# A change to a kernel

A Trainium2 kernel in Tile for eight cores. Each change is traced through the code before it is run; then its result is given, and at the end why.

## The inputs

From the reference program:

~~~python
kernel_name = 'mk_prb_d1_jaxref_r8_7be27f'
_drawn_inputs = setup_float32
def setup_float32(seed: int=0):
    np.random.seed(seed)
    _w = jnp.asarray
    def _L0_attn_setup():
        import jax, jax.numpy as jnp
        import numpy as np
        N, L, D_IN, H, HD, D_OUT = (4, 256, 128, 16, 64, 128)
        DIM = H * HD
        key = jax.random.key(0)
        ks = jax.random.split(key, 5)
        s_in = 1.0 / np.sqrt(D_IN)
        s_d = 1.0 / np.sqrt(DIM)
        return {'data': jax.random.normal(ks[0], (N, L, D_IN), jnp.float32), 'W_qkv': jax.random.uniform(ks[1], (D_IN, 3 * DIM), jnp.float32, -s_in, s_in), 'b_qkv': jax.random.uniform(ks[2], (3 * DIM,), jnp.float32, -s_in, s_in), 'W_out': jax.random.uniform(ks[3], (DIM, D_OUT), jnp.float32, -s_d, s_d), 'b_out': jax.random.uniform(ks[4], (D_OUT,), jnp.float32, -s_d, s_d)}
    _L0_attn_in = _L0_attn_setup()
    def _L0_ffn_setup():
        import jax, jax.numpy as jnp
        import numpy as np
        from jax import lax
        T, B, I, M, O = (32, 64, 128, 128, 128)
        def _xavier(key, shape):
            fan_out, fan_in = shape
            limit = float(np.sqrt(6.0 / (fan_in + fan_out)))
            return jax.random.uniform(key, shape, jnp.float32, -limit, limit)
        key = jax.random.key(0)
        ks = jax.random.split(key, 9)
        x = jax.random.normal(ks[0], (T, B, I), jnp.float32)
        return {'x': x, 'wf': _xavier(ks[1], (M, I)), 'uf': _xavier(ks[2], (M, M)), 'bf': jnp.zeros((M,), jnp.float32), 'wi': _xavier(ks[3], (M, I)), 'ui': _xavier(ks[4], (M, M)), 'bi': jnp.zeros((M,), jnp.float32), 'wc': _xavier(ks[5], (M, I)), 'uc': _xavier(ks[6], (M, M)), 'bc': jnp.zeros((M,), jnp.float32), 'wo': _xavier(ks[7], (O, I)), 'uo': _xavier(ks[8], (O, M)), 'bo': jnp.zeros((O,), jnp.float32), 'in_c': jnp.zeros((M,), jnp.float32)}
    _L0_ffn_in = _L0_ffn_setup()
    _d = {'L0_attn_data': _L0_attn_in['data'], 'L0_attn_W_qkv': _L0_attn_in['W_qkv'], 'L0_attn_b_qkv': _L0_attn_in['b_qkv'], 'L0_attn_W_out': _L0_attn_in['W_out'], 'L0_attn_b_out': _L0_attn_in['b_out'], 'L0_ffn_wf': _L0_ffn_in['wf'], 'L0_ffn_uf': _L0_ffn_in['uf'], 'L0_ffn_bf': _L0_ffn_in['bf'], 'L0_ffn_wi': _L0_ffn_in['wi'], 'L0_ffn_ui': _L0_ffn_in['ui'], 'L0_ffn_bi': _L0_ffn_in['bi'], 'L0_ffn_wc': _L0_ffn_in['wc'], 'L0_ffn_uc': _L0_ffn_in['uc'], 'L0_ffn_bc': _L0_ffn_in['bc'], 'L0_ffn_wo': _L0_ffn_in['wo'], 'L0_ffn_uo': _L0_ffn_in['uo'], 'L0_ffn_bo': _L0_ffn_in['bo'], 'L0_ffn_in_c': _L0_ffn_in['in_c']}
    _x0 = _d['L0_attn_data']
    _d['L0_attn_data'] = jax.random.normal(jax.random.fold_in(jax.random.key(0), 1), (8, 512, 128), dtype=_x0.dtype)
    del _x0
    return _d
def setup_float32(seed=0):
    import zlib
    import numpy as np
    out = dict(_drawn_inputs(seed))
    spreads = {'L0_ffn_bf': (0.0, 0.736),
     'L0_ffn_bi': (0.0, 0.698),
     'L0_ffn_bc': (0.0, 0.1),
     'L0_ffn_bo': (0.0, 0.1),
     'L0_ffn_in_c': (0.0, 0.8)}
    factors = {'L0_attn_W_qkv': 3.775, 'L0_attn_b_out': 3.666}
    for name, (base, spread) in spreads.items():
        noise = np.random.default_rng([zlib.crc32(name.encode()), seed]).standard_normal(out[name].shape)
        drawn = base * np.exp(spread * noise) if base else spread * noise
        out[name] = jnp.asarray(drawn.astype(out[name].dtype))
    for name, factor in factors.items():
        out[name] = (out[name] * factor).astype(out[name].dtype)
    return out
def setup_inputs():
    return {k: jnp.asarray(v).astype(jnp.bfloat16) for k, v in setup_float32(0).items()}
~~~

## The kernel

This version passes the check below.

~~~python
from contextlib import ExitStack
import concourse.bass as bass
from concourse import mybir
from concourse.masks import make_identity
from concourse.replica_groups import get_cc_xor_peer_info
AF = mybir.ActivationFunctionType
ALU = mybir.AluOpType
BF = mybir.dt.bfloat16
F32 = mybir.dt.float32
ET = mybir.EngineType
PSUM = bass.MemoryType.PSUM
ALL8 = [list(range(8))]
NP = 8
def input_shard_spec():
    return {"L0_attn_data": (("core_a", "core_b", "hbm"), None, None)}
def kernel(tc, ins, outs):
    nc = tc.nc
    full = lambda h: h[tuple(slice(None) for _ in h.shape)]
    ins = {k: full(v) for k, v in ins.items()}
    out = full(outs[0])
    with ExitStack() as es:
        cp = es.enter_context(tc.tile_pool(name="const", bufs=1))
        wp = es.enter_context(tc.tile_pool(name="work", bufs=2))
        ppool = es.enter_context(tc.tile_pool(name="pp", bufs=4))
        ps_s = es.enter_context(tc.tile_pool(name="ps_s", bufs=2, space=PSUM))
        ps_pv = es.enter_context(tc.tile_pool(name="ps_pv", bufs=1, space=PSUM))
        ps_y = es.enter_context(tc.tile_pool(name="ps_y", bufs=1, space=PSUM))
        ps_m = es.enter_context(tc.tile_pool(name="ps_m", bufs=2, space=PSUM))
        xl = cp.tile([128, 8, 64], BF, name="xl")
        call = cp.tile([128, 8, 64], BF, name="call")
        y_all = [cp.tile([128, 8, 2, 128], BF, name=f"yall{qh}") for qh in range(2)]
        cc = es.enter_context(
            tc.collective(
                replica_groups=ALL8, shared_outs=[xl[:], call[:], y_all[0][:], y_all[1][:]], sems=4
            )
        )
        es.enter_context(
            tc.manual_schedule(engines={ET.PE, ET.Activation, ET.DVE, ET.Pool, ET.SP})
        )
        x_sb = cp.tile([128, 4, 128], BF, name="x_sb")
        w_sb = cp.tile([128, 3072], BF, name="w_sb")
        wout = cp.tile([128, NP, 128], BF, name="wout")
        brow = cp.tile([128, 128], BF, name="brow")
        ffw = cp.tile([128, 8, 128], BF, name="ffw")
        erow = cp.tile([128, 5, 128], BF, name="erow")
        e0 = cp.tile([128, 2, 128], BF, name="e0")
        ident = cp.tile([128, 128], BF, name="ident")
        zz = cp.tile([128, 512], BF, name="zz")
        V = cp.tile([128, 4, 16, 65], BF, name="V")
        eps = cp.tile([128, 1], F32, name="eps")
        xsrc = ins["L0_attn_data"].flatten().rearrange("(p t d) -> p t d", p=128, t=4)
        W = ins["L0_attn_W_qkv"]
        nc.sync.dma_start(x_sb[:, 0:2], xsrc[:, 0:2])
        nc.sync.dma_start(x_sb[:, 2:4], xsrc[:, 2:4])
        w3 = w_sb[:].rearrange("p (k c) -> p k c", k=3)
        W3 = W.rearrange("p (k c) -> p k c", k=3)
        nc.scalar.dma_start(w3[:, :, 0:128], W3[:, :, 0:128])
        nc.vector.memset(zz[:], 0.0)
        nc.vector.memset(brow[:], 0.0)
        nc.vector.memset(eps[:], 1e-5)
        nc.vector.memset(e0[:], 0.0)
        nc.vector.memset(e0[0:1, 0, :], 1.0)
        nc.vector.memset(e0[0:1, 1, :], 0.5)
        nc.vector.memset(erow[:], 0.0)
        nc.vector.memset(V[:, :, :, 64:65], 1.0)
        make_identity(nc, ident[:])
        nc.scalar.preload_act_table(AF.Sqrt)
        nc.sync.dma_start(brow[0:24, :], ins["L0_attn_b_qkv"].rearrange("(r c) -> r c", r=24))
        nc.sync.dma_start(brow[24:25, :], ins["L0_ffn_in_c"].rearrange("(r c) -> r c", r=1))
        nc.sync.dma_start(w3[:, 1, 128:1024], W3[:, 1, 128:1024])
        nc.sync.dma_start(w3[:, 0, 128:1024], W3[:, 0, 128:1024])
        nc.sync.dma_start(w3[:, 2, 128:1024], W3[:, 2, 128:1024])
        for j, n in enumerate(["wf", "wc", "wi", "wo", "uf", "uc", "ui", "uo"]):
            nc.sync.dma_start(ffw[:, j, :], ins["L0_ffn_" + n])
        for j, n in enumerate(["L0_ffn_bf", "L0_ffn_bc", "L0_ffn_bi", "L0_ffn_bo", "L0_attn_b_out"]):
            nc.sync.dma_start(erow[0:1, j, :], ins[n].rearrange("(r c) -> r c", r=1))
        nc.sync.dma_start(wout[:], ins["L0_attn_W_out"].rearrange("(c p) o -> p c o", p=128))
        wq = lambda hp: w_sb[:, hp * 128 : hp * 128 + 128]
        wk = lambda hp: w_sb[:, 1024 + hp * 128 : 1024 + hp * 128 + 128]
        wv = lambda hp: w_sb[:, 2048 + hp * 128 : 2048 + hp * 128 + 128]
        mm = nc.tensor.matmul
        def warm(n, cols=512):
            wu = ps_m.tile([128, 512], F32, name="wu", tag="m")
            for j in range(n):
                mm(wu[:, 0:cols], zz[:, 0:128], zz[:, 0:cols], start=True, stop=True, skip_group_check=True)
        stats = cp.tile([128, 4, 6], F32, name="stats")
        mv = cp.tile([128, 4, 2], F32, name="mv")
        rstd = cp.tile([128, 4], F32, name="rstd")
        sd = cp.tile([128, 4], F32, name="sd")
        xn = cp.tile([128, 4, 128], BF, name="xn")
        xnT = cp.tile([128, 512], BF, name="xnT")
        def ln_stats(h):
            for t in (2 * h, 2 * h + 1):
                nc.vector.bn_stats(stats[:, t, :], x_sb[:, t, :])
            for t in (2 * h, 2 * h + 1):
                nc.vector.bn_aggr(mv[:, t, :], stats[:, t, :])
            sl = slice(2 * h, 2 * h + 2)
            nc.scalar.activation(sd[:, sl], mv[:, sl, 1], AF.Sqrt, bias=eps[:])
        def ln_apply(h):
            sl = slice(2 * h, 2 * h + 2)
            nc.vector.reciprocal(rstd[:, sl], sd[:, sl])
            for t in (2 * h, 2 * h + 1):
                nc.vector.tensor_scalar(
                    xn[:, t, :], x_sb[:, t, :], mv[:, t, 0:1], rstd[:, t : t + 1],
                    op0=ALU.subtract, op1=ALU.mult,
                )
        def ln_transpose(h):
            pt = ps_m.tile([128, 2, 128], BF, name="pt", tag="m")
            for j in range(2):
                nc.tensor.transpose(pt[:, j, :], xn[:, 2 * h + j, :], ident[:])
            nc.vector.tensor_copy(xnT[:, h * 256 : h * 256 + 256], pt[:].rearrange("p a b -> p (a b)"))
        bcol = cp.tile([128, 25], F32, name="bcol")
        KT = [cp.tile([128, 512], BF, name=f"kt{hp}") for hp in range(NP)]
        QT = [cp.tile([128, 512], BF, name=f"qt{hp}") for hp in range(NP)]
        def proj_k(hp):
            ps = ps_m.tile([128, 512], F32, name="pk", tag="m")
            mm(ps[:], wk(hp), xnT[:], start=True, stop=True)
            nc.vector.tensor_scalar(KT[hp][:], ps[:], bcol[:, 8 + hp : 9 + hp], None, op0=ALU.add)
        def proj_q(hp):
            ps = ps_m.tile([128, 512], F32, name="pq", tag="m")
            mm(ps[:], wq(hp), xnT[:], start=True, stop=True)
            nc.vector.tensor_scalar(QT[hp][:], ps[:], bcol[:, hp : hp + 1], None, op0=ALU.add)
        def proj_v(hp):
            ps = ps_m.tile([128, 4, 128], F32, name="pvv", tag="m")
            for t in range(4):
                mm(ps[:, t, :], xnT[:, t * 128 : (t + 1) * 128], wv(hp), start=t == 0, stop=t == 3, skip_group_check=True)
            nc.vector.tensor_copy(
                V[:, :, 2 * hp : 2 * hp + 2, 0:64], ps[:].rearrange("p t (h d) -> p t h d", h=2)
            )
        ffT = cp.tile([128, 8, 128], BF, name="ffT")
        def lstm_weights(half):
            p = ps_m.tile([128, 4, 128], BF, name="pw", tag="m")
            for j in range(4):
                nc.tensor.transpose(p[:, j, :], ffw[:, half * 4 + j, :], ident[:])
            nc.vector.tensor_scalar(
                ffT[:, half * 4 : half * 4 + 4 : 2, :], p[:, 0:4:2, :], 0.5, None, op0=ALU.mult
            )
            nc.vector.tensor_copy(ffT[:, half * 4 + 1 : half * 4 + 4 : 2, :], p[:, 1:4:2, :])
        st = [cp.tile([128, 4, 64], F32, name=f"st{i}") for i in range(2)]
        cbf = [cp.tile([128, 64], BF, name=f"cbf{i}") for i in range(2)]
        def lstm_init():
            nc.gpsimd.tensor_copy(st[0][:, 0, :], bcol[:, 24:25].to_broadcast([128, 64]))
            nc.gpsimd.tensor_copy(cbf[0][:], bcol[:, 24:25].to_broadcast([128, 64]))
        def lstm_gates(n):
            g = ps_m.tile([128, 3, 64], F32, name="g", tag="m")
            for j in range(3):
                mm(g[:, j, :], erow[:, j, :], e0[:, 0 if j == 1 else 1, 0:64], start=j == 0, stop=False, skip_group_check=True)
                mm(g[:, j, :], ffT[:, j, :], xl[:, n, :], start=False, stop=False, skip_group_check=True)
            for j in range(3):
                mm(g[:, j, :], ffT[:, 4 + j, :], cbf[n % 2][:], start=False, stop=j == 2, skip_group_check=True)
            return g
        def lstm_rest(n, g):
            s, s2 = st[n % 2], st[(n + 1) % 2]
            nc.scalar.activation(s[:, 1:4, :], g[:], AF.Tanh)
            nc.gpsimd.tensor_scalar(s[:, 1::2, :], s[:, 1::2, :], 0.5, 0.5, op0=ALU.mult, op1=ALU.add)
            m = wp.tile([128, 2, 64], F32, name="m")
            nc.gpsimd.tensor_tensor(m[:], s[:, 0::2, :], s[:, 1::2, :], op=ALU.mult)
            nc.gpsimd.tensor_tensor(cbf[(n + 1) % 2][:], m[:, 0, :], m[:, 1, :], op=ALU.add)
            if n < 7:
                nc.gpsimd.tensor_tensor(s2[:, 0, :], m[:, 0, :], m[:, 1, :], op=ALU.add)
        h_sb = cp.tile([128, 4, 128], F32, name="h_sb")
        def c_exchange():
            inc = cc.remote_dma_broadcast_einops(
                call[:], cbf[0][:], remote_sem=cc.sems[1], repeat="R p f -> S p R f"
            )
            cc.wait_inc(cc.sems[1], inc, acquire=[call[:]])
        def h_mm():
            ps = ps_m.tile([128, 4, 128], F32, name="hps", tag="m")
            cf = call[:].rearrange("p r f -> p (r f)")
            for t in range(4):
                sl = slice(t * 128, (t + 1) * 128)
                mm(ps[:, t, :], e0[:, 0, :], erow[:, 3, :], start=t == 0, stop=False, skip_group_check=True)
                mm(ps[:, t, :], xnT[:, sl], ffT[:, 3, :], start=False, stop=False, skip_group_check=True)
                mm(ps[:, t, :], cf[:, sl], ffT[:, 7, :], start=False, stop=t == 3, skip_group_check=True)
            return ps
        OT = cp.tile([128, NP, 512], BF, name="OT")
        yac = ps_y.tile([128, 4, 128], F32, name="yac")
        P = {}
        def qk(u, kp):
            hp, qh = u
            s = ps_s.tile([128, 2, 2, 256], F32, name="s")
            for k2 in range(2):
                kt = kp * 2 + k2
                for hd in range(2):
                    pr = slice(hd * 64, hd * 64 + 64)
                    mm(
                        s[:, hd, k2, :], KT[hp][pr, kt * 128 : (kt + 1) * 128],
                        QT[hp][pr, qh * 256 : qh * 256 + 256],
                        start=k2 == 0, stop=k2 == 1, skip_group_check=True,
                    )
            return s
        def exp(u, kp, s):
            p = ppool.tile([128, 2, 2, 256], BF, name="p")
            nc.scalar.activation(p[:], s[:], AF.Exp, scale=0.125)
            P[u, kp] = p
        def pv(u):
            hp, qh = u
            ps = ps_pv.tile([128, 2, 2, 65], F32, name="pvt")
            for kt in range(4):
                for qt in range(2):
                    for hd in range(2):
                        mm(
                            ps[:, qt, hd, :], P[u, kt // 2][:, hd, kt % 2, qt * 128 : (qt + 1) * 128],
                            V[:, kt, hp * 2 + hd, :], start=(kt == 0 and qt == 0 and hd == 0),
                            stop=(kt == 3 and qt == 1 and hd == 1), skip_group_check=True,
                        )
            return ps
        O = {}
        def norm(u, ps):
            rl = wp.tile([128, 2, 2, 1], F32, name="rl")
            nc.vector.reciprocal(rl[:], ps[:, :, :, 64:65])
            o = wp.tile([128, 2, 2, 64], BF, name="o")
            nc.vector.tensor_tensor(o[:], ps[:, :, :, 0:64], rl[:].to_broadcast([128, 2, 2, 64]), op=ALU.mult)
            O[u] = o
        def o_transpose(u):
            hp, qh = u
            pt = ps_m.tile([128, 2, 128], BF, name="pto", tag="m")
            for qt in range(2):
                nc.tensor.transpose(pt[:, qt, :], O[u][:, qt].rearrange("p h d -> p (h d)"), ident[:])
            nc.vector.tensor_scalar(
                OT[:, hp, qh * 256 : qh * 256 + 256], pt[:].rearrange("p a b -> p (a b)"),
                bcol[:, 16 + hp : 17 + hp], None, op0=ALU.add,
            )
        def y_init():
            for t in range(4):
                mm(yac[:, t, :], ident[:], x_sb[:, t, :], start=t == 0, stop=False, skip_group_check=True)
            for t in range(4):
                mm(yac[:, t, :], e0[:, 0, :], erow[:, 4, :], start=False, stop=False, skip_group_check=True)
        def y_part(u, last):
            hp, qh = u
            for qt in range(2):
                t = qh * 2 + qt
                mm(
                    yac[:, t, :], OT[:, hp, t * 128 : (t + 1) * 128], wout[:, hp, :],
                    start=False, stop=last and qt == 1, skip_group_check=True,
                )
        y_sb = [cp.tile([128, 2, 128], BF, name=f"y{qh}") for qh in range(2)]
        def finish(qh):
            sl = slice(qh * 2, qh * 2 + 2)
            nc.vector.tensor_tensor(y_sb[qh][:], yac[:, sl, :], h_sb[:, sl, :], op=ALU.add)
            recv = cc.sems[2 + qh]
            ydst = y_all[qh]
            for arm in tc.SwitchCoreId([ET.Pool], n=256):
                r = arm.logical % 8
                peer = get_cc_xor_peer_info(arm.logical, r, node_id_4=arm.node_id_4)
                cc.remote_dma(
                    ydst[:, r].rearrange("p a b -> p (a b)"), y_sb[qh][:].rearrange("p a b -> p (a b)"),
                    remote_sem=recv, pid=peer.peer_pid, routing_id=peer.peer_routing_id,
                    dma_engine_mask=peer.peer_dma_mask,
                )
                if r == 0:
                    masks = [
                        get_cc_xor_peer_info(arm.logical + j, j, node_id_4=arm.node_id_4).peer_dma_mask
                        for j in range(8)
                    ]
                    cc.wait_inc(recv, sum(bin(m).count("1") for m in masks), acquire=[ydst[:]])
        def store():
            pid = nc.sync.partition_id()
            with tc.If(pid == 0):
                for qh in range(2):
                    nc.sync.dma_start(
                        out.flatten().rearrange("(r p t o) -> p r t o", r=8, p=128, t=4)[:, :, qh * 2 : qh * 2 + 2, :],
                        y_all[qh][:],
                    )
        U = [(hp, qh) for hp in range(6) for qh in range(2)] + [(6, 0), (7, 0), (6, 1), (7, 1)]
        PIECES = {}
        for p in range(6):
            PIECES[2 * p] = [(proj_k, p + 1), (proj_q, p + 1)]
            PIECES[2 * p + 1] = [(proj_v, p + 1)]
        PIECES[11] = [(proj_v, 6), (proj_k, 7)]
        PIECES[12] = [(proj_q, 7), (proj_v, 7)]
        warm(9)
        ln_stats(0)
        ln_apply(0)
        ln_transpose(0)
        ln_stats(1)
        nc.scalar.preload_act_table(AF.Exp)
        ptb = ps_m.tile([128, 128], BF, name="ptb", tag="m")
        nc.tensor.transpose(ptb[:], brow[:], ident[:])
        nc.vector.tensor_copy(bcol[:], ptb[:, 0:25])
        ps0 = ps_m.tile([128, 2, 256], F32, name="ps0", tag="m")
        mm(ps0[:, 0, :], wk(0), xnT[:, 0:256], start=True, stop=False, skip_group_check=True)
        mm(ps0[:, 1, :], wq(0), xnT[:, 0:256], start=False, stop=True, skip_group_check=True)
        nc.vector.tensor_scalar(KT[0][:, 0:256], ps0[:, 0, :], bcol[:, 8:9], None, op0=ALU.add)
        nc.scalar.activation(QT[0][:, 0:256], ps0[:, 1, :], AF.Identity, bias=bcol[:, 0:1])
        ln_apply(1)
        ln_transpose(1)
        s00 = qk(U[0], 0)
        exp(U[0], 0, s00)
        inc = cc.remote_dma_broadcast_einops(
            xl[:], xnT[:].rearrange("p (s f) -> p s f", s=8), remote_sem=cc.sems[0],
            rearrange="R P S F -> S P R F",
        )
        cc.wait_inc(cc.sems[0], inc, acquire=[xl[:]])
        ps1 = ps_m.tile([128, 2, 256], F32, name="ps1", tag="m")
        mm(ps1[:, 0, :], wk(0), xnT[:, 256:512], start=True, stop=False, skip_group_check=True)
        mm(ps1[:, 1, :], wq(0), xnT[:, 256:512], start=False, stop=True, skip_group_check=True)
        nc.vector.tensor_scalar(KT[0][:, 256:512], ps1[:, 0, :], bcol[:, 8:9], None, op0=ALU.add)
        nc.vector.tensor_scalar(QT[0][:, 256:512], ps1[:, 1, :], bcol[:, 0:1], None, op0=ALU.add)
        s01 = qk(U[0], 1)
        exp(U[0], 1, s01)
        proj_v(0)
        lstm_init()
        n_u = len(U)
        step = 0
        hps = None
        for i in range(0, n_u + 2):
            if i > 0 and i < n_u:
                s0 = qk(U[i], 0)
                exp(U[i], 0, s0)
                s1 = qk(U[i], 1)
                if i >= 2 and step < 8:
                    g = lstm_gates(step)
                    lstm_rest(step, g)
                    step += 1
                    if step == 8:
                        c_exchange()
                if i == 12:
                    hps = h_mm()
                exp(U[i], 1, s1)
                if i == 12:
                    nc.scalar.activation(h_sb[:], hps[:], AF.Tanh)
            if i == 0:
                for half in range(2):
                    lstm_weights(half)
            if i == 1:
                y_init()
            if i >= 2:
                o_transpose(U[i - 2])
            for f, p in PIECES.get(i, ()):
                f(p)
            if 1 <= i <= n_u:
                norm(U[i - 1], pv(U[i - 1]))
            if i >= 2:
                y_part(U[i - 2], i - 2 == n_u - 1)
                if U[i - 2] == (7, 0):
                    finish(0)
                if U[i - 2] == (7, 1):
                    finish(1)
        store()
~~~

## The check

Each version is built for the chip and then run in the instruction-level simulator with its race detector on. The run must end, and the outputs must be finite and agree with the reference within bounds. A version can fail by a data race, a semaphore race, a deadlock, NaN or inf, wrong values, a read of memory that it has not written, or a refusal by the build. The simulator fills memory that was never written with NaN and refuses most reads of bytes that still belong to an earlier tile. Tile gives a tile its slot at its first write; tiles of one tag take their slots in the order in which the code first writes them, while other ready work may be reordered; a deadlock over slots is found when the kernel is built.

## Change 1, to the kernel above

~~~diff
--- before.py
+++ after.py
@@ -28,10 +28,10 @@
         ps_m = es.enter_context(tc.tile_pool(name="ps_m", bufs=2, space=PSUM))
         xl = cp.tile([128, 8, 64], BF, name="xl")
         call = cp.tile([128, 8, 64], BF, name="call")
-        y_all = [cp.tile([128, 8, 2, 128], BF, name=f"yall{qh}") for qh in range(2)]
+        y_all = [cp.tile([128 if j == 0 else 64, 8, 2, 128], BF, name=f"yall{j}") for j in range(3)]
         cc = es.enter_context(
             tc.collective(
-                replica_groups=ALL8, shared_outs=[xl[:], call[:], y_all[0][:], y_all[1][:]], sems=4
+                replica_groups=ALL8, shared_outs=[xl[:], call[:]] + [y[:] for y in y_all], sems=5
             )
         )
         es.enter_context(
@@ -48,67 +48,81 @@
         zz = cp.tile([128, 512], BF, name="zz")
         V = cp.tile([128, 4, 16, 65], BF, name="V")
         eps = cp.tile([128, 1], F32, name="eps")
-        xsrc = ins["L0_attn_data"].flatten().rearrange("(p t d) -> p t d", p=128, t=4)
+        X = ins["L0_attn_data"].flatten().rearrange("(l d) -> l d", d=128)
+        xhi = X[256:512, :].rearrange("(t p a) d -> a p t d", t=2, a=2)
         W = ins["L0_attn_W_qkv"]
-        nc.sync.dma_start(x_sb[:, 0:2], xsrc[:, 0:2])
-        nc.sync.dma_start(x_sb[:, 2:4], xsrc[:, 2:4])
         w3 = w_sb[:].rearrange("p (k c) -> p k c", k=3)
         W3 = W.rearrange("p (k c) -> p k c", k=3)
-        nc.scalar.dma_start(w3[:, :, 0:128], W3[:, :, 0:128])
+        gate_names = ["wf", "wc", "wi", "wo", "uf", "uc", "ui", "uo"]
+        nc.sync.dma_start(x_sb[:, 0:2], X[0:256, :].rearrange("(p t) d -> p t d", t=2))
+        nc.scalar.dma_start(x_sb[0:64, 2:4], xhi[0])
+        nc.gpsimd.dma_start(x_sb[64:128, 2:4], xhi[1])
+        nc.sync.dma_start(w3[:, :, 0:256], W3[:, :, 0:256])
+        nc.scalar.preload_act_table(AF.Sqrt)
         nc.vector.memset(zz[:], 0.0)
         nc.vector.memset(brow[:], 0.0)
         nc.vector.memset(eps[:], 1e-5)
+        make_identity(nc, ident[:])
         nc.vector.memset(e0[:], 0.0)
         nc.vector.memset(e0[0:1, 0, :], 1.0)
         nc.vector.memset(e0[0:1, 1, :], 0.5)
         nc.vector.memset(erow[:], 0.0)
-        nc.vector.memset(V[:, :, :, 64:65], 1.0)
-        make_identity(nc, ident[:])
-        nc.scalar.preload_act_table(AF.Sqrt)
+        nc.gpsimd.memset(V[:, :, :, 64:65], 1.0)
         nc.sync.dma_start(brow[0:24, :], ins["L0_attn_b_qkv"].rearrange("(r c) -> r c", r=24))
         nc.sync.dma_start(brow[24:25, :], ins["L0_ffn_in_c"].rearrange("(r c) -> r c", r=1))
-        nc.sync.dma_start(w3[:, 1, 128:1024], W3[:, 1, 128:1024])
-        nc.sync.dma_start(w3[:, 0, 128:1024], W3[:, 0, 128:1024])
-        nc.sync.dma_start(w3[:, 2, 128:1024], W3[:, 2, 128:1024])
-        for j, n in enumerate(["wf", "wc", "wi", "wo", "uf", "uc", "ui", "uo"]):
-            nc.sync.dma_start(ffw[:, j, :], ins["L0_ffn_" + n])
-        for j, n in enumerate(["L0_ffn_bf", "L0_ffn_bc", "L0_ffn_bi", "L0_ffn_bo", "L0_attn_b_out"]):
+        for j in (0, 1, 2):
+            nc.gpsimd.dma_start(ffw[:, j, :], ins["L0_ffn_" + gate_names[j]])
+        for j in (4, 5, 6, 3):
+            nc.sync.dma_start(ffw[:, j, :], ins["L0_ffn_" + gate_names[j]])
+        for j, n in enumerate(["L0_ffn_bf", "L0_ffn_bc", "L0_ffn_bi"]):
             nc.sync.dma_start(erow[0:1, j, :], ins[n].rearrange("(r c) -> r c", r=1))
+        for k in (2, 1, 0):
+            nc.sync.dma_start(w3[:, k, 256:1024], W3[:, k, 256:1024])
+        nc.sync.dma_start(erow[0:1, 4, :], ins["L0_attn_b_out"].rearrange("(r c) -> r c", r=1))
         nc.sync.dma_start(wout[:], ins["L0_attn_W_out"].rearrange("(c p) o -> p c o", p=128))
+        nc.sync.dma_start(ffw[:, 7, :], ins["L0_ffn_uo"])
+        nc.sync.dma_start(erow[0:1, 3, :], ins["L0_ffn_bo"].rearrange("(r c) -> r c", r=1))
         wq = lambda hp: w_sb[:, hp * 128 : hp * 128 + 128]
         wk = lambda hp: w_sb[:, 1024 + hp * 128 : 1024 + hp * 128 + 128]
         wv = lambda hp: w_sb[:, 2048 + hp * 128 : 2048 + hp * 128 + 128]
         mm = nc.tensor.matmul
+        yac = ps_y.tile([128, 4, 128], F32, name="yac")
+        XB = ps_pv.tile([128, 512], F32, name="xb")
+        pv_ps = XB[:, 0:260].rearrange("p (a b c) -> p a b c", a=2, b=2)
+        g_ps = XB[:, 260:452].rearrange("p (a b) -> p a b", a=3)
         def warm(n, cols=512):
-            wu = ps_m.tile([128, 512], F32, name="wu", tag="m")
             for j in range(n):
-                mm(wu[:, 0:cols], zz[:, 0:128], zz[:, 0:cols], start=True, stop=True, skip_group_check=True)
+                mm(yac[:].rearrange("p a b -> p (a b)")[:, 0:cols], zz[:, 0:128], zz[:, 0:cols],
+                   start=True, stop=True, skip_group_check=True)
         stats = cp.tile([128, 4, 6], F32, name="stats")
         mv = cp.tile([128, 4, 2], F32, name="mv")
         rstd = cp.tile([128, 4], F32, name="rstd")
         sd = cp.tile([128, 4], F32, name="sd")
         xn = cp.tile([128, 4, 128], BF, name="xn")
         xnT = cp.tile([128, 512], BF, name="xnT")
-        def ln_stats(h):
-            for t in (2 * h, 2 * h + 1):
+        def layer_norm():
+            for t in range(4):
                 nc.vector.bn_stats(stats[:, t, :], x_sb[:, t, :])
-            for t in (2 * h, 2 * h + 1):
+            for t in range(4):
                 nc.vector.bn_aggr(mv[:, t, :], stats[:, t, :])
-            sl = slice(2 * h, 2 * h + 2)
-            nc.scalar.activation(sd[:, sl], mv[:, sl, 1], AF.Sqrt, bias=eps[:])
-        def ln_apply(h):
-            sl = slice(2 * h, 2 * h + 2)
-            nc.vector.reciprocal(rstd[:, sl], sd[:, sl])
-            for t in (2 * h, 2 * h + 1):
-                nc.vector.tensor_scalar(
+            nc.scalar.activation(sd[:], mv[:, :, 1], AF.Sqrt, bias=eps[:])
+            nc.scalar.preload_act_table(AF.Exp)
+            nc.vector.reciprocal(rstd[:], sd[:])
+            for t, eng in ((0, nc.vector), (2, nc.gpsimd), (1, nc.vector), (3, nc.gpsimd)):
+                eng.tensor_scalar(
                     xn[:, t, :], x_sb[:, t, :], mv[:, t, 0:1], rstd[:, t : t + 1],
                     op0=ALU.subtract, op1=ALU.mult,
                 )
-        def ln_transpose(h):
-            pt = ps_m.tile([128, 2, 128], BF, name="pt", tag="m")
-            for j in range(2):
-                nc.tensor.transpose(pt[:, j, :], xn[:, 2 * h + j, :], ident[:])
-            nc.vector.tensor_copy(xnT[:, h * 256 : h * 256 + 256], pt[:].rearrange("p a b -> p (a b)"))
+            for h in range(2):
+                pt = ps_m.tile([128, 2, 128], BF, name="pt", tag="m")
+                for j in range(2):
+                    nc.tensor.transpose(pt[:, j, :], xn[:, 2 * h + j, :], ident[:])
+                dst, src = xnT[:, h * 256 : h * 256 + 256], pt[:].rearrange("p a b -> p (a b)")
+                if h == 0:
+                    nc.vector.tensor_copy(dst, src)
+                else:
+                    nc.scalar.copy(dst, src)
+                warm(1)
         bcol = cp.tile([128, 25], F32, name="bcol")
         KT = [cp.tile([128, 512], BF, name=f"kt{hp}") for hp in range(NP)]
         QT = [cp.tile([128, 512], BF, name=f"qt{hp}") for hp in range(NP)]
@@ -119,6 +133,9 @@
         def proj_q(hp):
             ps = ps_m.tile([128, 512], F32, name="pq", tag="m")
             mm(ps[:], wq(hp), xnT[:], start=True, stop=True)
+            if hp == 0:
+                nc.scalar.activation(QT[hp][:], ps[:], AF.Identity, bias=bcol[:, hp : hp + 1])
+                return
             nc.vector.tensor_scalar(QT[hp][:], ps[:], bcol[:, hp : hp + 1], None, op0=ALU.add)
         def proj_v(hp):
             ps = ps_m.tile([128, 4, 128], F32, name="pvv", tag="m")
@@ -142,7 +159,7 @@
             nc.gpsimd.tensor_copy(st[0][:, 0, :], bcol[:, 24:25].to_broadcast([128, 64]))
             nc.gpsimd.tensor_copy(cbf[0][:], bcol[:, 24:25].to_broadcast([128, 64]))
         def lstm_gates(n):
-            g = ps_m.tile([128, 3, 64], F32, name="g", tag="m")
+            g = g_ps
             for j in range(3):
                 mm(g[:, j, :], erow[:, j, :], e0[:, 0 if j == 1 else 1, 0:64], start=j == 0, stop=False, skip_group_check=True)
                 mm(g[:, j, :], ffT[:, j, :], xl[:, n, :], start=False, stop=False, skip_group_check=True)
@@ -151,14 +168,14 @@
             return g
         def lstm_rest(n, g):
             s, s2 = st[n % 2], st[(n + 1) % 2]
-            nc.scalar.activation(s[:, 1:4, :], g[:], AF.Tanh)
+            nc.scalar.activation(s[:, 1:4, :], g, AF.Tanh)
             nc.gpsimd.tensor_scalar(s[:, 1::2, :], s[:, 1::2, :], 0.5, 0.5, op0=ALU.mult, op1=ALU.add)
             m = wp.tile([128, 2, 64], F32, name="m")
             nc.gpsimd.tensor_tensor(m[:], s[:, 0::2, :], s[:, 1::2, :], op=ALU.mult)
             nc.gpsimd.tensor_tensor(cbf[(n + 1) % 2][:], m[:, 0, :], m[:, 1, :], op=ALU.add)
             if n < 7:
                 nc.gpsimd.tensor_tensor(s2[:, 0, :], m[:, 0, :], m[:, 1, :], op=ALU.add)
-        h_sb = cp.tile([128, 4, 128], F32, name="h_sb")
+        h_sb = cp.tile([128, 4, 128], BF, name="h_sb")
         def c_exchange():
             inc = cc.remote_dma_broadcast_einops(
                 call[:], cbf[0][:], remote_sem=cc.sems[1], repeat="R p f -> S p R f"
@@ -173,52 +190,62 @@
                 mm(ps[:, t, :], xnT[:, sl], ffT[:, 3, :], start=False, stop=False, skip_group_check=True)
                 mm(ps[:, t, :], cf[:, sl], ffT[:, 7, :], start=False, stop=t == 3, skip_group_check=True)
             return ps
+        def h_add():
+            for t in range(4):
+                mm(yac[:, t, :], ident[:], h_sb[:, t, :], start=False, stop=False, skip_group_check=True)
         OT = cp.tile([128, NP, 512], BF, name="OT")
-        yac = ps_y.tile([128, 4, 128], F32, name="yac")
         P = {}
-        def qk(u, kp):
-            hp, qh = u
-            s = ps_s.tile([128, 2, 2, 256], F32, name="s")
-            for k2 in range(2):
-                kt = kp * 2 + k2
+        def s_tiles(u):
+            nt = u[2]
+            nk = 4 // nt
+            return nk, 128 * nt, 4 // nk
+        def qk(u, j):
+            hp, t0, _ = u
+            nk, nq, _ = s_tiles(u)
+            s = ps_s.tile([128, 2, nk, nq], F32, name="s")
+            for k in range(nk):
+                kt = j * nk + k
                 for hd in range(2):
                     pr = slice(hd * 64, hd * 64 + 64)
                     mm(
-                        s[:, hd, k2, :], KT[hp][pr, kt * 128 : (kt + 1) * 128],
-                        QT[hp][pr, qh * 256 : qh * 256 + 256],
-                        start=k2 == 0, stop=k2 == 1, skip_group_check=True,
+                        s[:, hd, k, :], KT[hp][pr, kt * 128 : (kt + 1) * 128],
+                        QT[hp][pr, t0 * 128 : t0 * 128 + nq],
+                        start=k == 0, stop=k == nk - 1, skip_group_check=True,
                     )
             return s
-        def exp(u, kp, s):
-            p = ppool.tile([128, 2, 2, 256], BF, name="p")
+        def exp(u, j, s):
+            nk, nq, _ = s_tiles(u)
+            p = ppool.tile([128, 2, nk, nq], BF, name="p")
             nc.scalar.activation(p[:], s[:], AF.Exp, scale=0.125)
-            P[u, kp] = p
+            P[u, j] = p
         def pv(u):
-            hp, qh = u
-            ps = ps_pv.tile([128, 2, 2, 65], F32, name="pvt")
+            hp, t0, nt = u
+            nk, _, _ = s_tiles(u)
             for kt in range(4):
-                for qt in range(2):
+                for qt in range(nt):
                     for hd in range(2):
                         mm(
-                            ps[:, qt, hd, :], P[u, kt // 2][:, hd, kt % 2, qt * 128 : (qt + 1) * 128],
+                            pv_ps[:, qt, hd, :], P[u, kt // nk][:, hd, kt % nk, qt * 128 : (qt + 1) * 128],
                             V[:, kt, hp * 2 + hd, :], start=(kt == 0 and qt == 0 and hd == 0),
-                            stop=(kt == 3 and qt == 1 and hd == 1), skip_group_check=True,
+                            stop=(kt == 3 and qt == nt - 1 and hd == 1), skip_group_check=True,
                         )
-            return ps
         O = {}
-        def norm(u, ps):
+        def norm(u):
+            nt = u[2]
             rl = wp.tile([128, 2, 2, 1], F32, name="rl")
-            nc.vector.reciprocal(rl[:], ps[:, :, :, 64:65])
+            nc.vector.reciprocal(rl[:, 0:nt], pv_ps[:, 0:nt, :, 64:65])
             o = wp.tile([128, 2, 2, 64], BF, name="o")
-            nc.vector.tensor_tensor(o[:], ps[:, :, :, 0:64], rl[:].to_broadcast([128, 2, 2, 64]), op=ALU.mult)
+            nc.vector.tensor_tensor(
+                o[:, 0:nt], pv_ps[:, 0:nt, :, 0:64], rl[:, 0:nt].to_broadcast([128, nt, 2, 64]), op=ALU.mult
+            )
             O[u] = o
         def o_transpose(u):
-            hp, qh = u
+            hp, t0, nt = u
             pt = ps_m.tile([128, 2, 128], BF, name="pto", tag="m")
-            for qt in range(2):
+            for qt in range(nt):
                 nc.tensor.transpose(pt[:, qt, :], O[u][:, qt].rearrange("p h d -> p (h d)"), ident[:])
             nc.vector.tensor_scalar(
-                OT[:, hp, qh * 256 : qh * 256 + 256], pt[:].rearrange("p a b -> p (a b)"),
+                OT[:, hp, t0 * 128 : (t0 + nt) * 128], pt[:, 0:nt].rearrange("p a b -> p (a b)"),
                 bcol[:, 16 + hp : 17 + hp], None, op0=ALU.add,
             )
         def y_init():
@@ -226,101 +253,102 @@
                 mm(yac[:, t, :], ident[:], x_sb[:, t, :], start=t == 0, stop=False, skip_group_check=True)
             for t in range(4):
                 mm(yac[:, t, :], e0[:, 0, :], erow[:, 4, :], start=False, stop=False, skip_group_check=True)
-        def y_part(u, last):
-            hp, qh = u
-            for qt in range(2):
-                t = qh * 2 + qt
+        def y_part(u):
+            hp, t0, nt = u
+            for t in range(t0, t0 + nt):
                 mm(
                     yac[:, t, :], OT[:, hp, t * 128 : (t + 1) * 128], wout[:, hp, :],
-                    start=False, stop=last and qt == 1, skip_group_check=True,
+                    start=False, stop=hp == NP - 1, skip_group_check=True,
                 )
-        y_sb = [cp.tile([128, 2, 128], BF, name=f"y{qh}") for qh in range(2)]
-        def finish(qh):
-            sl = slice(qh * 2, qh * 2 + 2)
-            nc.vector.tensor_tensor(y_sb[qh][:], yac[:, sl, :], h_sb[:, sl, :], op=ALU.add)
-            recv = cc.sems[2 + qh]
-            ydst = y_all[qh]
+        y_sb = [cp.tile([128, 2 if j == 0 else 1, 128], BF, name=f"y{j}") for j in range(3)]
+        def finish(j):
+            t0, nt = ((0, 2), (2, 1), (3, 1))[j]
+            nc.vector.tensor_copy(y_sb[j][:], yac[:, t0 : t0 + nt, :])
+            recv = cc.sems[2 + j]
+            ydst = y_all[j]
+            if j == 0:
+                moves = [(lambda r: ydst[:, r].rearrange("p a b -> p (a b)"), y_sb[j][:].rearrange("p a b -> p (a b)"))]
+            else:
+                moves = [
+                    (lambda r, a=a: ydst[:, r, a, :], y_sb[j][a * 64 : a * 64 + 64, 0, :]) for a in range(2)
+                ]
             for arm in tc.SwitchCoreId([ET.Pool], n=256):
                 r = arm.logical % 8
                 peer = get_cc_xor_peer_info(arm.logical, r, node_id_4=arm.node_id_4)
-                cc.remote_dma(
-                    ydst[:, r].rearrange("p a b -> p (a b)"), y_sb[qh][:].rearrange("p a b -> p (a b)"),
-                    remote_sem=recv, pid=peer.peer_pid, routing_id=peer.peer_routing_id,
-                    dma_engine_mask=peer.peer_dma_mask,
-                )
+                for dst, src in moves:
+                    cc.remote_dma(
+                        dst(r), src, remote_sem=recv, pid=peer.peer_pid,
+                        routing_id=peer.peer_routing_id, dma_engine_mask=peer.peer_dma_mask,
+                    )
                 if r == 0:
                     masks = [
-                        get_cc_xor_peer_info(arm.logical + j, j, node_id_4=arm.node_id_4).peer_dma_mask
-                        for j in range(8)
+                        get_cc_xor_peer_info(arm.logical + q, q, node_id_4=arm.node_id_4).peer_dma_mask
+                        for q in range(8)
                     ]
-                    cc.wait_inc(recv, sum(bin(m).count("1") for m in masks), acquire=[ydst[:]])
+                    cc.wait_inc(
+                        recv, len(moves) * sum(bin(m).count("1") for m in masks), acquire=[ydst[:]]
+                    )
         def store():
             pid = nc.sync.partition_id()
             with tc.If(pid == 0):
-                for qh in range(2):
+                for j, (lo, n) in enumerate(((0, 256), (256, 128), (384, 128))):
                     nc.sync.dma_start(
-                        out.flatten().rearrange("(r p t o) -> p r t o", r=8, p=128, t=4)[:, :, qh * 2 : qh * 2 + 2, :],
-                        y_all[qh][:],
+                        out[:, lo : lo + n, :].rearrange("r (p a) o -> p r a o", a=2), y_all[j][:]
                     )
-        U = [(hp, qh) for hp in range(6) for qh in range(2)] + [(6, 0), (7, 0), (6, 1), (7, 1)]
-        PIECES = {}
-        for p in range(6):
-            PIECES[2 * p] = [(proj_k, p + 1), (proj_q, p + 1)]
-            PIECES[2 * p + 1] = [(proj_v, p + 1)]
-        PIECES[11] = [(proj_v, 6), (proj_k, 7)]
-        PIECES[12] = [(proj_q, 7), (proj_v, 7)]
+        U = [(hp, t0, 2) for hp in range(5) for t0 in (0, 2)]
+        U += [(5, 0, 2), (6, 0, 2), (7, 0, 2), (5, 2, 2), (6, 2, 2), (7, 2, 1), (7, 3, 1)]
+        n_u = len(U)
+        PIECES = {
+            1: [(proj_v, 1), (proj_k, 2)],
+            2: [(proj_q, 2)],
+            3: [(proj_v, 2), (proj_k, 3)],
+            4: [(proj_q, 3)],
+            5: [(proj_v, 3), (proj_k, 4)],
+            6: [(proj_q, 4), (proj_v, 4)],
+            7: [(proj_k, 5)],
+            8: [(proj_q, 5), (proj_v, 5)],
+            9: [(proj_k, 6), (proj_q, 6)],
+            10: [(proj_v, 6), (proj_k, 7)],
+            11: [(proj_q, 7)],
+            12: [(proj_v, 7)],
+        }
+        FIRST_STEP, H_SLOT = 2, 12
         warm(9)
-        ln_stats(0)
-        ln_apply(0)
-        ln_transpose(0)
-        ln_stats(1)
-        nc.scalar.preload_act_table(AF.Exp)
+        layer_norm()
         ptb = ps_m.tile([128, 128], BF, name="ptb", tag="m")
         nc.tensor.transpose(ptb[:], brow[:], ident[:])
         nc.vector.tensor_copy(bcol[:], ptb[:, 0:25])
-        ps0 = ps_m.tile([128, 2, 256], F32, name="ps0", tag="m")
-        mm(ps0[:, 0, :], wk(0), xnT[:, 0:256], start=True, stop=False, skip_group_check=True)
-        mm(ps0[:, 1, :], wq(0), xnT[:, 0:256], start=False, stop=True, skip_group_check=True)
-        nc.vector.tensor_scalar(KT[0][:, 0:256], ps0[:, 0, :], bcol[:, 8:9], None, op0=ALU.add)
-        nc.scalar.activation(QT[0][:, 0:256], ps0[:, 1, :], AF.Identity, bias=bcol[:, 0:1])
-        ln_apply(1)
-        ln_transpose(1)
-        s00 = qk(U[0], 0)
-        exp(U[0], 0, s00)
+        proj_q(0)
+        proj_k(0)
         inc = cc.remote_dma_broadcast_einops(
             xl[:], xnT[:].rearrange("p (s f) -> p s f", s=8), remote_sem=cc.sems[0],
             rearrange="R P S F -> S P R F",
         )
         cc.wait_inc(cc.sems[0], inc, acquire=[xl[:]])
-        ps1 = ps_m.tile([128, 2, 256], F32, name="ps1", tag="m")
-        mm(ps1[:, 0, :], wk(0), xnT[:, 256:512], start=True, stop=False, skip_group_check=True)
-        mm(ps1[:, 1, :], wq(0), xnT[:, 256:512], start=False, stop=True, skip_group_check=True)
-        nc.vector.tensor_scalar(KT[0][:, 256:512], ps1[:, 0, :], bcol[:, 8:9], None, op0=ALU.add)
-        nc.vector.tensor_scalar(QT[0][:, 256:512], ps1[:, 1, :], bcol[:, 0:1], None, op0=ALU.add)
-        s01 = qk(U[0], 1)
-        exp(U[0], 1, s01)
-        proj_v(0)
         lstm_init()
-        n_u = len(U)
+        warm(2)
         step = 0
-        hps = None
         for i in range(0, n_u + 2):
-            if i > 0 and i < n_u:
-                s0 = qk(U[i], 0)
-                exp(U[i], 0, s0)
-                s1 = qk(U[i], 1)
-                if i >= 2 and step < 8:
-                    g = lstm_gates(step)
-                    lstm_rest(step, g)
+            if i < n_u:
+                sts = [qk(U[i], j) for j in range(s_tiles(U[i])[2])]
+                exp(U[i], 0, sts[0])
+                if i >= FIRST_STEP and step < 8:
+                    lstm_gates(step)
+                    lstm_rest(step, g_ps)
                     step += 1
                     if step == 8:
                         c_exchange()
-                if i == 12:
+                if len(sts) == 2:
+                    exp(U[i], 1, sts[1])
+                if i == H_SLOT:
                     hps = h_mm()
-                exp(U[i], 1, s1)
-                if i == 12:
                     nc.scalar.activation(h_sb[:], hps[:], AF.Tanh)
+                if i == H_SLOT + 1:
+                    h_add()
             if i == 0:
+                proj_v(0)
+                proj_k(1)
+                proj_q(1)
                 for half in range(2):
                     lstm_weights(half)
             if i == 1:
@@ -330,11 +358,10 @@
             for f, p in PIECES.get(i, ()):
                 f(p)
             if 1 <= i <= n_u:
-                norm(U[i - 1], pv(U[i - 1]))
+                pv(U[i - 1])
+                norm(U[i - 1])
             if i >= 2:
-                y_part(U[i - 2], i - 2 == n_u - 1)
-                if U[i - 2] == (7, 0):
-                    finish(0)
-                if U[i - 2] == (7, 1):
-                    finish(1)
+                y_part(U[i - 2])
+                if U[i - 2] in ((7, 0, 2), (7, 2, 1), (7, 3, 1)):
+                    finish((7, 0, 2) == U[i - 2] and 0 or U[i - 2][1] - 1)
         store()
~~~

### Trace

1. The diff, in order.
- `y_all` becomes three tiles: [128,8,2,128], then two of [64,8,2,128]. `sems` goes from 4 to 5.
- Loads: `x_sb` tiles 0–1 take rows 2p+t, and tiles 2–3 take two 64-partition halves. Weight, `ffw` and `erow` DMAs are reordered.
- `yac` is created early and `warm` writes it. `XB`, one PSUM bank, holds `pv_ps` (columns 0–259) and `g_ps` (260–451).
- `layer_norm` merges the halves, with some work on Pool and ACT. `proj_q(0)` uses ACT.
- `h_sb` turns BF, and `h_add` adds it into `yac` on PE.
- Units become (hp, t0, nt), and `s_tiles` sets the score shapes.
- `finish(j)` covers three column groups with `cc.sems[2 + j]`; `store` makes three DMAs.
- `U`, `PIECES`, the main loop and the call to `finish` are rewritten.

2. Token layout. `xhi` places token 256+128t+2p+a at partition 64a+p of tile 2+t. `y_all[1]` should take rows `a*64 : a*64+64` of tile 2 into `[:, r, a, :]`, and the store maps "(p a)" to 256+2p+a. These agree. All cores use one permutation, so the LSTM chunks of 64 columns stay matched through `call`. The layout closes.

3. PSUM banks. An `s` tile is 2·2·256 fp32 = 4 KiB, or 2·4·128 fp32 = 4 KiB: two banks, twice, makes 4. `ps_m` has 2, `ps_pv` 1, `ps_y` 1: 8 in all. In `qk`, each hd half is 512 fp32, one bank, with start at k = 0 and its own clear. Fits.

4. Can the two groups in `XB` spoil each other? The Trainium skill's page on PSUM says that a first matmul clears the written-bits of the whole bank and not the data, so only open groups suffer. In slot i the nine gate matmuls are issued together, then `pv(U[i-1])` runs all its matmuls. PE completes matmuls in program order, so no group is open when the other starts. ACT's read of `g_ps` and DVE's read of `pv_ps` touch the same tile as the next PE writes, and same-bank accesses of two engines within a tensor are serialized. Closed.

5. `yac`. Warm writes finish on PE before `y_init` at i=1, whose t=0 matmul carries start and clears the bank; the rest overwrite or add. `h_add` at i=13 adds with start=False, after `h_mm` at i=12. `U` has 10+7 = 17 units; (7,0,2) is index 12, so its `y_part` comes at i=14, after `h_add`. Closed.

6. Projections before use. U[2]=(1,0,2) needs K1 and Q1: produced at i=0. U[10], hp 5: K at 7, Q at 8, V at 8. U[11], hp 6: K and Q at 9, V at 10. U[12], hp 7: K at 10, Q at 11; V at 12, used by `pv` at 13. The last, U[16]=(7,3,1), has nk=4, nq=128 and one score tile; `exp` with j=0 alone, and `P[u, kt // 4]` is index 0. Each producer is written earlier.

7. LSTM steps run at i=2 to 9, and `c_exchange` follows step 7 at i=9 on `cc.sems[1]`. `ffw` and `ffT` are filled by DMAs issued before the loop and by `lstm_weights` at i=0.

8. Engine legality. Pool's new `tensor_scalar` reads `x_sb`, `mv` and `rstd`, all SBUF. `nc.scalar.copy` reads PSUM into SBUF. `h_sb` in BF feeds PE from SBUF. No operand breaks the PSUM access table.

9. Which index does `finish` get? The line is `finish((7, 0, 2) == U[i - 2] and 0 or U[i - 2][1] - 1)`. It groups as `((A == B) and 0) or (t0 - 1)`.
- i=14, U[12]=(7,0,2): True and 0 gives 0, which is falsy, so the `or` arm is taken: 0 − 1 = −1.
- i=17, U[15]=(7,2,1): False, so 2 − 1 = 1.
- i=18, U[16]=(7,3,1): 3 − 1 = 2.
The calls are finish(-1), finish(1), finish(2). Index 0 never occurs.

10. What does finish(-1) do? `((0, 2), (2, 1), (3, 1))[-1]` is (3,1). `y_sb[-1]` is `y_sb[2]`, `y_all[-1]` is `y_all[2]`, and `cc.sems[2 + j]` is `cc.sems[1]`. Python raises nothing, and the shapes [128,1,128] agree. It sends an unfinished tile 3 into `y_all[2]` on core 0.

11. Who writes `y_all[0]`? Its only mentions are its allocation, `shared_outs`, `ydst = y_all[j]` with j in −1, 1, 2, and the read in `store`. No remote DMA, memset or acquire touches it. `store` on pid 0 executes `nc.sync.dma_start(out[:, 0:256, :]..., y_all[0][:])`. That reads 8·2·128·2 = 4096 bytes on each of 128 partitions which nobody wrote. It happens on every schedule; half of the output would come from it.

12. Side effects. `cc.sems[1]` is now also raised on core 0 by finish(-1). Core 1 may reach it once its own copies of c have arrived, while core 0's copy from another core is still under way. Core 0's c wait could then be met by different increments, since nothing orders core 1's send after core 0's wait. Also `y_all[2]` on core 0 is written twice by each peer, under sems 1 and 4; nothing on the sending core waits for the first write to land at core 0, and the Trainium skill's DMA page says two DMAs through the same engine are not ordered. Both are possible and depend on how the detector follows remote traffic.

13. Remaining `finish` pieces: for j=1 and 2, two moves per core and `len(moves) *` the mask sum agree, and five semaphores cover indices 2 to 4.

14. Weighing. The certain fault is the never-written `y_all[0]`, read by the store, whether met while the kernel is built or when the simulator reaches the DMA. The semaphore reuse on `cc.sems[1]` and the double write to `y_all[2]` are possible earlier reports. NaN in the output would be the same fault under another name. The forecast is a failure by a read of memory that was never written.

Verdict before the run: it reads memory that it has not written, or goes out of bounds (chance of passing: 2 in 100).

### Result

The version read memory that it had not written, or went out of bounds.

~~~text
concourse.bass_interp.WorkerFailure: Worker process crashed during simulation: 1 (exit code 1)
Worker 1 raised RuntimeError: Attempt to read data for sbuf tensor yall0_117 (id: 8) accessed memory that's uninitialized
~~~

## Trying a fix

Steps 9 to 11 of the trace found this fault. The message's `yall0` is `y_all[0]`: the `and 0 or` expression turns the intended index 0 into −1, so no send ever fills that tile and the first DMA in `store` reads it unwritten. The repair must supply index 0.

~~~diff
--- before.py
+++ after.py
@@ -364,4 +364,4 @@
                 y_part(U[i - 2])
                 if U[i - 2] in ((7, 0, 2), (7, 2, 1), (7, 3, 1)):
-                    finish((7, 0, 2) == U[i - 2] and 0 or U[i - 2][1] - 1)
+                    finish(0 if U[i - 2] == (7, 0, 2) else U[i - 2][1] - 1)
         store()
~~~

The calls become finish(0), finish(1) and finish(2), so each `y_all` tile is filled once under its own semaphore, and `cc.sems[1]` serves `call` alone. At i=14 all parts of columns 0 and 1 are in `yac`. The remaining risk is a fault that the first one hid: the store's access pattern, the two 64-partition moves on one semaphore, or the shared bank of `XB`. None shows in the code, so a pass is likely. Chance of passing: 85 in 100.

The patched version passed the check.

The pass confirms that index 0 was the missing one: all three `y_all` tiles are now written before `store` reads them, and the outputs agree with the reference. It does not show what the failing version's other hazards would have done, and the patched version was not run on a chip. The patch cures the fault. It adds no order and gives up nothing of the change: the three column groups and their semaphores remain.

## Why change 1 failed

Python's own rule decides the case: `cond and 0 or other` can never yield 0 from its middle term, because 0 is falsy, and a list or tuple takes −1 as its last entry without an error. Before the change the calls were the constants `finish(0)` and `finish(1)`, so no index was computed.

A chip would be harmed too: by the code, rows 0–255 of every batch of the output would be whatever bytes lay in that SBUF.

The trace in hindsight. Steps 9 to 11 decided it, and they hold: index −1, the silent wrap-round, then a store of a tile without a writer.

Step 12's first doubt is sound by the code: core 1's send in finish(-1) follows only core 1's own arrivals of c, and nothing orders its raise of core 0's `cc.sems[1]` before or after core 0's wait for c on that semaphore. The detector reports a remote increment left unordered in that way, but the failing run stopped at the read, so the doubt was not put to the test. Its second doubt, the double write by each peer to core 0's `y_all[2]` under `cc.sems[1]` and `cc.sems[4]`, was not tested either. The patched version has neither, because its calls use indices 0, 1 and 2, hence `cc.sems[2]`, `cc.sems[3]` and `cc.sems[4]`, one call each.

Recounted: 8·2·128·2 = 4096 bytes per partition, and half of the 512 rows, both right.

To carry over. When a call's index is computed with `cond and 0 or other`, evaluate it for each value that reaches it, since 0 is falsy and a resulting −1 indexes a Python list silently; then check that every buffer the final store reads was the target of some call.
